# Spreading the background routing and shared-expert PE work over more attention steps: step table, piece emission, held down-projection bank, and the vector engine's shared-expert ordering

A Trainium2 kernel in raw Bass, reviewed for correctness before it was run.

## The reference

~~~python
import numpy as np
import jax
import jax.numpy as jnp
def _softmax(x, axis=-1):
    return jax.nn.softmax(x, axis=axis)
def _gelu(x):
    return jax.nn.gelu(x, approximate=True)
def _silu(x):
    return jax.nn.silu(x)
def _sigmoid(x):
    return jax.nn.sigmoid(x)
def _layernorm(x, axis=-1, eps=1e-05):
    m = jnp.mean(x, axis=axis, keepdims=True)
    v = jnp.var(x, axis=axis, keepdims=True)
    return (x - m) / jnp.sqrt(v + eps)
def _scatter_add(tgt, idx, src, axis=0):
    return tgt.at[idx].add(src)
def _segment_sum(src, seg, n):
    return jax.ops.segment_sum(src, seg, n)
kernel_name = 'mk_hybrid_d1_jaxref_r8_8d0e67'
def setup_inputs(seed: int=0):
    np.random.seed(seed)
    _w = jnp.asarray
    def _L0_attn_a_setup():
        import math
        import jax, jax.numpy as jnp
        import numpy as np
        B, T, C = (2, 256, 256)
        H, G = (16, 4)
        D = C // H
        KV = G * D
        SOFT_CAP = 50.0
        EPS = 1e-06
        def _rmsnorm(x, w):
            rms = jnp.linalg.norm(x, axis=-1, keepdims=True) / math.sqrt(x.shape[-1])
            return w * (x / (rms + EPS))
        def _rotary_tables(seq_len, dim):
            inv_freq = 1.0 / 10000.0 ** (jnp.arange(0, dim, 2, dtype=jnp.float32) / dim)
            t = jnp.arange(seq_len, dtype=jnp.float32)
            freqs = jnp.outer(t, inv_freq)
            return (jnp.cos(freqs), jnp.sin(freqs))
        def _apply_rope(x, cos, sin):
            d = x.shape[-1] // 2
            x1, x2 = (x[..., :d], x[..., d:])
            c = cos[None, :, None, :]
            s = sin[None, :, None, :]
            return jnp.concatenate([x1 * c + x2 * s, -x1 * s + x2 * c], axis=-1)
        key = jax.random.key(seed)
        ks = jax.random.split(key, 5)
        s = 1.0 / math.sqrt(C)
        return {'x': jax.random.normal(ks[0], (B, T, C), jnp.float32), 'Wq': jax.random.normal(ks[1], (C, C), jnp.float32) * s, 'Wk': jax.random.normal(ks[2], (KV, C), jnp.float32) * s, 'Wv': jax.random.normal(ks[3], (KV, C), jnp.float32) * s, 'Wo': jax.random.normal(ks[4], (C, C), jnp.float32) * s, 'bo': jnp.zeros((C,), jnp.float32), 'q_norm_w': jnp.ones((D,), jnp.float32), 'k_norm_w': jnp.ones((D,), jnp.float32)}
    _L0_attn_a_in = _L0_attn_a_setup()
    def _L0_attn_b_setup():
        import jax, jax.numpy as jnp
        import numpy as np
        C = 8.0
        B, S, D = (4, 512, 256)
        key = jax.random.key(seed)
        k1, k2, k3, k4 = jax.random.split(key, 4)
        x = jax.random.normal(k1, (B, S, D), dtype=jnp.float32)
        std = 1.0 / np.sqrt(D)
        Wa = jax.random.normal(k2, (D, D), dtype=jnp.float32) * std
        Wx = jax.random.normal(k3, (D, D), dtype=jnp.float32) * std
        ba = jnp.zeros((D,), dtype=jnp.float32)
        bx = jnp.zeros((D,), dtype=jnp.float32)
        u = jax.random.uniform(k4, (D,), minval=0.9, maxval=0.999, dtype=jnp.float32)
        Lam = -jnp.log(u ** (-1.0 / C) - 1.0)
        return {'x': x, 'Wa': Wa, 'Wx': Wx, 'ba': ba, 'bx': bx, 'Lam': Lam}
    _L0_attn_b_in = _L0_attn_b_setup()
    def _L0_ffn_setup():
        import jax, jax.numpy as jnp
        import numpy as np
        TOP_K = 6
        N_GROUP = 8
        TOPK_GROUP = 3
        CAPACITY = 96
        RSF = 1.0
        key = jax.random.key(seed)
        ks = jax.random.split(key, 8)
        B, S, H = (1, 512, 256)
        E, M = (64, 176)
        MS = 352
        sc = 0.02
        return {'hidden_states': jax.random.normal(ks[0], (B, S, H), jnp.float32), 'gate_weight': jax.random.normal(ks[1], (E, H), jnp.float32) * sc, 'Wg': jax.random.normal(ks[2], (E, M, H), jnp.float32) * sc, 'Wu': jax.random.normal(ks[3], (E, M, H), jnp.float32) * sc, 'Wd': jax.random.normal(ks[4], (E, H, M), jnp.float32) * sc, 'Sg': jax.random.normal(ks[5], (MS, H), jnp.float32) * sc, 'Su': jax.random.normal(ks[6], (MS, H), jnp.float32) * sc, 'Sd': jax.random.normal(ks[7], (H, MS), jnp.float32) * sc}
    _L0_ffn_in = _L0_ffn_setup()
    _d = {'L0_attn_a_x': _L0_attn_a_in['x'], 'L0_attn_a_Wq': _L0_attn_a_in['Wq'], 'L0_attn_a_Wk': _L0_attn_a_in['Wk'], 'L0_attn_a_Wv': _L0_attn_a_in['Wv'], 'L0_attn_a_Wo': _L0_attn_a_in['Wo'], 'L0_attn_a_bo': _L0_attn_a_in['bo'], 'L0_attn_a_q_norm_w': _L0_attn_a_in['q_norm_w'], 'L0_attn_a_k_norm_w': _L0_attn_a_in['k_norm_w'], 'L0_attn_b_Wa': _L0_attn_b_in['Wa'], 'L0_attn_b_Wx': _L0_attn_b_in['Wx'], 'L0_attn_b_ba': _L0_attn_b_in['ba'], 'L0_attn_b_bx': _L0_attn_b_in['bx'], 'L0_attn_b_Lam': _L0_attn_b_in['Lam'], 'L0_ffn_gate_weight': _L0_ffn_in['gate_weight'], 'L0_ffn_Wg': _L0_ffn_in['Wg'], 'L0_ffn_Wu': _L0_ffn_in['Wu'], 'L0_ffn_Wd': _L0_ffn_in['Wd'], 'L0_ffn_Sg': _L0_ffn_in['Sg'], 'L0_ffn_Su': _L0_ffn_in['Su'], 'L0_ffn_Sd': _L0_ffn_in['Sd']}
    _x0 = _d['L0_attn_a_x']
    _d['L0_attn_a_x'] = jax.random.normal(jax.random.fold_in(jax.random.key(seed), 1), (1, 2048, 256), dtype=_x0.dtype)
    del _x0
    return _d
def reference(L0_attn_a_x, L0_attn_a_Wq, L0_attn_a_Wk, L0_attn_a_Wv, L0_attn_a_Wo, L0_attn_a_bo, L0_attn_a_q_norm_w, L0_attn_a_k_norm_w, L0_attn_b_Wa, L0_attn_b_Wx, L0_attn_b_ba, L0_attn_b_bx, L0_attn_b_Lam, L0_ffn_gate_weight, L0_ffn_Wg, L0_ffn_Wu, L0_ffn_Wd, L0_ffn_Sg, L0_ffn_Su, L0_ffn_Sd):
    def _L0_attn_a_ref(x, Wq, Wk, Wv, Wo, bo, q_norm_w, k_norm_w):
        import math
        import jax, jax.numpy as jnp
        import numpy as np
        B, T, C = (2, 256, 256)
        H, G = (16, 4)
        D = C // H
        KV = G * D
        SOFT_CAP = 50.0
        EPS = 1e-06
        def _rmsnorm(x, w):
            rms = jnp.linalg.norm(x, axis=-1, keepdims=True) / math.sqrt(x.shape[-1])
            return w * (x / (rms + EPS))
        def _rotary_tables(seq_len, dim):
            inv_freq = 1.0 / 10000.0 ** (jnp.arange(0, dim, 2, dtype=jnp.float32) / dim)
            t = jnp.arange(seq_len, dtype=jnp.float32)
            freqs = jnp.outer(t, inv_freq)
            return (jnp.cos(freqs), jnp.sin(freqs))
        def _apply_rope(x, cos, sin):
            d = x.shape[-1] // 2
            x1, x2 = (x[..., :d], x[..., d:])
            c = cos[None, :, None, :]
            s = sin[None, :, None, :]
            return jnp.concatenate([x1 * c + x2 * s, -x1 * s + x2 * c], axis=-1)
        b, t, c = x.shape
        q = (x @ Wq.T).reshape(b, t, H, D)
        k = (x @ Wk.T).reshape(b, t, G, D)
        v = (x @ Wv.T).reshape(b, t, G, D)
        cos, sin = _rotary_tables(t, D)
        q = _apply_rope(_rmsnorm(q, q_norm_w), cos, sin)
        k = _apply_rope(_rmsnorm(k, k_norm_w), cos, sin)
        q = q.transpose(0, 2, 1, 3)
        k = jnp.repeat(k.transpose(0, 2, 1, 3), H // G, axis=1)
        v = jnp.repeat(v.transpose(0, 2, 1, 3), H // G, axis=1)
        att = jnp.einsum('bhqd,bhkd->bhqk', q, k) / math.sqrt(D)
        causal = jnp.tril(jnp.ones((t, t), bool))
        att = jnp.where(causal[None, None], att, -jnp.inf)
        att = SOFT_CAP * jnp.tanh(att / SOFT_CAP)
        att = jax.nn.softmax(att, axis=-1)
        y = jnp.einsum('bhqk,bhkd->bhqd', att, v)
        y = y.transpose(0, 2, 1, 3).reshape(b, t, c)
        return y @ Wo.T + bo
    def _L0_attn_b_ref(x, Wa, Wx, ba, bx, Lam):
        import jax, jax.numpy as jnp
        import numpy as np
        C = 8.0
        B, S, D = (4, 512, 256)
        r = jax.nn.sigmoid(jnp.einsum('bsd,hd->bsh', x, Wa) + ba)
        i = jax.nn.sigmoid(jnp.einsum('bsd,hd->bsh', x, Wx) + bx)
        log_a = -C * jax.nn.softplus(-Lam) * r
        a = jnp.exp(log_a)
        u = jnp.sqrt(1.0 - a ** 2) * (i * x)
        a_t = jnp.moveaxis(a, 1, 0)
        u_t = jnp.moveaxis(u, 1, 0)
        def step(h, au):
            at, ut = au
            h = at * h + ut
            return (h, h)
        h0 = jnp.zeros((x.shape[0], x.shape[2]), dtype=x.dtype)
        _, y = jax.lax.scan(step, h0, (a_t, u_t))
        return jnp.moveaxis(y, 0, 1)
    def _L0_ffn_ref(hidden_states, gate_weight, Wg, Wu, Wd, Sg, Su, Sd):
        import jax, jax.numpy as jnp
        import numpy as np
        TOP_K = 6
        N_GROUP = 8
        TOPK_GROUP = 3
        CAPACITY = 96
        RSF = 1.0
        B, S, H = hidden_states.shape
        E, M, _ = Wg.shape
        K, NG, TG, C = (TOP_K, N_GROUP, TOPK_GROUP, CAPACITY)
        x = hidden_states.reshape(-1, H)
        T = x.shape[0]
        logits = x.astype(jnp.float32) @ gate_weight.astype(jnp.float32).T
        scores = jax.nn.softmax(logits, axis=-1)
        group_scores = scores.reshape(T, NG, E // NG).max(axis=-1)
        _, gidx = jax.lax.top_k(group_scores, TG)
        gmask = jnp.zeros((T, NG), scores.dtype).at[jnp.arange(T)[:, None], gidx].set(1.0)
        smask = jnp.repeat(gmask, E // NG, axis=1)
        tmp_scores = jnp.where(smask > 0, scores, 0.0)
        topk_w, topk_i = jax.lax.top_k(tmp_scores, K)
        topk_w = topk_w * RSF
        flat = topk_i.reshape(-1)
        oh = jax.nn.one_hot(flat, E, dtype=jnp.int32)
        pos = jnp.sum(jnp.cumsum(oh, axis=0) * oh, axis=-1) - 1
        slot = flat * C + jnp.minimum(pos, C - 1)
        tok = jnp.arange(T * K) // K
        buf = jnp.zeros((E * C, H), x.dtype).at[slot].set(x[tok]).reshape(E, C, H)
        g = jnp.einsum('ech,emh->ecm', buf, Wg)
        u = jnp.einsum('ech,emh->ecm', buf, Wu)
        out = jnp.einsum('ecm,ehm->ech', jax.nn.silu(g) * u, Wd).reshape(E * C, H)
        yk = out[slot].reshape(T, K, H)
        y = jnp.sum(yk * topk_w[..., None].astype(yk.dtype), axis=1)
        shared = jax.nn.silu(x @ Sg.T) * (x @ Su.T) @ Sd.T
        return (y + shared).reshape(B, S, H)
    x = L0_attn_a_x
    x = x + _L0_attn_a_ref(_layernorm(x, axis=-1), L0_attn_a_Wq, L0_attn_a_Wk, L0_attn_a_Wv, L0_attn_a_Wo, L0_attn_a_bo, L0_attn_a_q_norm_w, L0_attn_a_k_norm_w)
    x = x + _L0_ffn_ref(_layernorm(x, axis=-1), L0_ffn_gate_weight, L0_ffn_Wg, L0_ffn_Wu, L0_ffn_Wd, L0_ffn_Sg, L0_ffn_Su, L0_ffn_Sd)
    x = x + _L0_attn_b_ref(_layernorm(x, axis=-1), L0_attn_b_Wa, L0_attn_b_Wx, L0_attn_b_ba, L0_attn_b_bx, L0_attn_b_Lam)
    x = x + _L0_ffn_ref(_layernorm(x, axis=-1), L0_ffn_gate_weight, L0_ffn_Wg, L0_ffn_Wu, L0_ffn_Wd, L0_ffn_Sg, L0_ffn_Su, L0_ffn_Sd)
    return x
_drawn_inputs = setup_inputs
def setup_inputs(seed=0):
    import zlib
    import numpy as np
    out = dict(_drawn_inputs(seed))
    spreads = {'L0_attn_a_bo': (0.0, 0.1),
     'L0_attn_a_q_norm_w': (1.0, 0.558),
     'L0_attn_a_k_norm_w': (1.0, 0.6),
     'L0_attn_b_ba': (0.0, 0.641),
     'L0_attn_b_bx': (0.0, 0.395)}
    factors = {'L0_ffn_gate_weight': 8.0, 'L0_ffn_Wg': 8.0, 'L0_ffn_Wu': 8.0, 'L0_ffn_Wd': 8.0}
    for name, (base, spread) in spreads.items():
        noise = np.random.default_rng([zlib.crc32(name.encode()), seed]).standard_normal(out[name].shape)
        drawn = base * np.exp(spread * noise) if base else spread * noise
        out[name] = jnp.asarray(drawn.astype(out[name].dtype))
    for name, factor in factors.items():
        out[name] = (out[name] * factor).astype(out[name].dtype)
    return out
~~~

## The kernel before

This version passed the check below.

Parts that the change does not touch are left out, as marked.

~~~python
from contextlib import ExitStack
import numpy as np
import concourse.bass as bass
from concourse import mybir
F32 = mybir.dt.float32
BF16 = mybir.dt.bfloat16
U32 = mybir.dt.uint32
I32 = mybir.dt.int32
ALU = mybir.AluOpType
ACT = mybir.ActivationFunctionType
AX = mybir.AxisListType
P = 128
T, C = 2048, 256
NT = T // P
CT = 4
NC = NT // CT
CW = CT * P
CH = C // P
H, G, D = 16, 4, 16
HG = H // G
QK = H + G
NPART = 6
SOFT_CAP = 50.0
E, M, CAP, TOPK, NGRP, TOPG = 64, 176, 96, 6, 8, 3
MH = M // 2
MS = 352
SMS = [(0, 128), (128, 256), (256, MS)]
SC = len(SMS)
EU = 8
EH = 4
NH = E // EH
RW = C + E + 4
VCOL = C + E
NACC = 4
YROWS = NACC * T + E
NXP = 2
K0 = NC - 1
QR = 24
BIG, YBIG = 8192.0, 16384.0
GATES = (0, 2, 1, 3)
ZW = 688
VW = 32
LN_EPS, RMS_EPS = 1e-5, 1e-6
# ... lines 44 to 70 left out
def hybrid_kernel(nc, x_d, wqkv_d, wo_d, bo_d, nw_d, gate_d, wgu_d, wd_d, sgu_d, sd_d, wab_d, bab_d,
                  const_d, cs_d, out_d, where):
    with ExitStack() as whole:
        def sem(name):
            return whole.enter_context(nc.semaphore(name))
        def keep(name, shape, dt=F32):
            return whole.enter_context(nc.sbuf_tensor(name, shape, dt))
        buf_d = [nc.dram_tensor(f"expert_in{f}", [E * CAP, RW], F32).ap() for f in range(2)]
        y_d = [nc.dram_tensor(f"expert_out{f}", [YROWS, C], F32).ap() for f in range(2)]
        buf_e = [b.rearrange("(e s) c -> s e c", s=CAP) for b in buf_d]
        xn_d = nc.dram_tensor("normed", [T, C], F32).ap()
        PS = whole.enter_context(nc.psum_tensor("PS", [P, 8, 512], F32))
        X = keep("X", [P, NT, C])
# ... lines 84 to 97 left out
        xp = [keep(f"xp{i}", [P, CT, RW]) for i in range(NXP)]
        didx = [keep(f"didx{i}", [P, CT, TOPK], U32) for i in range(NXP)]
        red = keep("red", [P, CT])
        rsum = keep("rsum", [P, CT])
# ... lines 102 to 113 left out
        sth = keep("sth", [P, 2, CW])
        sact = keep("sact", [P, SC, CW])
        shared_space = keep("shared_space", [P, NT * QK * D])
        qk = shared_space[:].rearrange("p (t h d) -> p t h d", t=NT, h=QK)
# ... lines 118 to 121 left out
        sta = shared_space[:, 7 * CT * E:7 * CT * E + CW]
        def const(name):
            return consts[:, where[name][0]:where[name][1]]
        x_loaded = [sem(f"x_loaded{c}") for c in range(NC)]
# ... lines 126 to 130 left out
        bab_loaded, wab_loaded = map(sem, ("bab_loaded", "wab_loaded"))
        tails_psum, tails_ready, parts_ready, spare_psum, spare_taken = map(
            sem, ("tails_psum", "tails_ready", "parts_ready", "spare_psum", "spare_taken"))
        scores_ready, tanh_done, exp_done, probs_used, av_copied = map(
            sem, ("scores_ready", "tanh_done", "exp_done", "probs_used", "av_copied"))
# ... lines 136 to 140 left out
        shared_psum, shared_tanh, shared_act, shared_out, shared_added = map(
            sem, ("shared_psum", "shared_tanh", "shared_act", "shared_out", "shared_added"))
        dispatched = [sem(f"dispatched{i}") for i in range(NXP)]
        stored = [sem(f"stored{i}") for i in range(NXP)]
        last_index, last_rows, last_stored = map(sem, ("last_index", "last_rows", "last_stored"))
        w_ld = [sem(f"expert_weights{i}") for i in range(EU)]
# ... lines 147 to 221 left out
        def slot_values(dve, k):
            b, c = k % NXP, k % NC
            dve.scalar_tensor_tensor(nov, slot, CAP - 1.5, selb[:], ALU.is_lt, ALU.mult)
            dve.tensor_tensor(val, bcast(const("base"), 1, [P, CT, E]), slot, ALU.subtract)
            dve.drain()
            dve.tensor_tensor(val, val, nov, ALU.mult)
            dve.tensor_tensor(xp[b][:, :, C:C + E], wsel, nov, ALU.mult)
            dve.tensor_copy(xp[b][:, :, VCOL], const("ycode")[:, CT * c:CT * (c + 1)])
        def overflow(dve):
            dve.tensor_tensor(tw[:, :, E:2 * E], selb[:], nov, ALU.subtract)
# ... lines 232 to 235 left out
        def destination_rows(dve, k):
            return dve.tensor_scalar(didx[k % NXP][:], v8[:, :, 0:TOPK], -1.0, BIG, ALU.mult, ALU.add)
        def overflow_weights(dve, k):
            b, c = k % NXP, k % NC
            dve.tensor_tensor(tw[:, :, E:2 * E], tw[:, :, E:2 * E], bcast(const("tok")[:, CT * c:CT * (c + 1)], 2, [P, CT, E]), ALU.mult)
            return dve.tensor_tensor(tw[:, :, 0:E], wsel, xp[b][:, :, C:C + E], ALU.subtract)
        def dispatch_rows(pool, k):
            f, b = k // NC, k % NXP
            pool.wait_ge(rows_ready, k + 1)
            pool.wait_ge(routed, k + 1)
            for r in range(CT):
                for j in range(TOPK):
                    pool.indirect_dma_start(
                        out=buf_d[f], out_offset=bass.IndirectOffsetOnAxis(ap=didx[b][:, r, j:j + 1], axis=0),
                        in_=xp[b][:, r, :], in_offset=None, bounds_check=E * CAP - 1, oob_is_err=False)\
                        .then_inc(dispatched[b], 16)
        def store_normed(sp, k):
            sp.wait_ge(rows_ready, k + 1)
            sp.dma_start(xn_d.rearrange("(i p) c -> p i c", p=P)[:, (k % NC) * CT:(k % NC + 1) * CT, :],
                         xp[k % NXP][:, :, 0:C]).then_inc(stored[k % NXP], 16)
        with ExitStack() as ctx:
            def sb(name, shape, dt=F32):
                return ctx.enter_context(nc.sbuf_tensor(name, shape, dt))
# ... lines 259 to 276 left out
            QT = sb("QT", [NPART * D, QR, CW], BF16)
            KT = sb("KT", [NPART * D, G, T], BF16)
            V = sb("V", [P, G, NT, VW])
            tails = sb("tails", [P, G, NT])
            PR = sb("PR", [P, 3, HG, CW])
            av = sb("av", [P, 2, CW])
            rd = sb("rd", [P, CT, HG])
            ya = sb("ya", [P, CT, C])
            xna = [sact[:, 0:2, :].rearrange("p m (q n) -> p (m q) n", q=2), sth[:].rearrange("p m (q n) -> p (m q) n", q=2)]
            xnaT = [xnT, av]
            vrep = ya[:, 0:2, :].rearrange("p a (g j d) -> p (a g) j d", g=2, j=HG)
            yT = av
            zero = sb("zero", [P, ZW])
            S0, AV0, BG0 = 0, 4, 6
            block = ctx.enter_context(nc.Block())
            def first_step(c, g):
                return G * sum(CT * (i + 1) for i in range(c)) + g * CT * (c + 1)
            def cols(c, s):
                return max(0, s - CT * c) * P
            routed_in = (2, 3, 3)
            route_at = (dict(rows=11, logits=13, shared=(18, 34, 41), place=24, over=43, down=45),
                        dict(rows=11, logits=13, shared=(15, 22, 24), place=19, over=26, down=28),
                        dict(rows=34, logits=38, shared=(40, 47, 49), place=45, over=53, down=55))
            turned_values = ((6, 10, 14), (10, 18, 26), (16, 29, 39), (20, 36, 51))
            turned_heads = (31, 31, 32, 32, 33, 36, 36, 37, 37, 38)
            gate_piece, logits_piece = {}, {}
            @block.sync
            def _(sp):
                xt = x_d.rearrange("(i p) c -> p i c", p=P)
                sp.dma_start(X[:, 0:CT, :], xt[:, 0:CT, :]).then_inc(x_loaded[0], 16)
                sp.dma_start(consts[:], const_d).then_inc(c_loaded, 16)
                sp.dma_start(wqkv[:], wqkv_d).then_inc(w_loaded, 16)
                for c in range(1, NC):
                    sp.dma_start(X[:, CT * c:CT * (c + 1), :], xt[:, CT * c:CT * (c + 1), :]).then_inc(x_loaded[c], 16)
                sp.dma_start(cs[:], cs_d).then_inc(r_loaded, 16)
                sp.dma_start(nw[:], nw_d).then_inc(r_loaded, 16)
                sp.dma_start(bo[:], bo_d).then_inc(bo_loaded, 16)
                sp.dma_start(wo[:], wo_d).then_inc(wo_loaded, 16)
                for dst, src in ((wgate, gate_d), (sgu, sgu_d), (sd, sd_d)):
                    sp.dma_start(dst[:], src).then_inc(weights2_loaded, 16)
                sp.wait_ge(zero_ready, 1)
# ... lines 318 to 340 left out
            def _(pe):
                pe.wait_ge(c_loaded, 16)
                for c in range(NC):
# ... lines 344 to 346 left out
                    for h in range(CH):
                        for r in range(CT):
                            last = pe.transpose(PS[:, 2 * (c % 2) + h, r * P:(r + 1) * P], xna[c % 2][:, r, h * P:(h + 1) * P], const("ident"))
                    last.then_inc(xnaT_psum, 1)
                    pe.wait_ge(xnaT_ready, c + 1)
                    if c == 0:
                        pe.wait_ge(w_loaded, 16)
                    for r in range(CT):
                        if c:
                            pe.wait_ge(qkv_copied, CT * (c - 1) + r + 1)
                        for h in range(CH):
                            last = pe.matmul(PS[:, 4 + r, 0:(H + 2 * G) * D], xnaT[c % 2][:, h, r * P:(r + 1) * P], wqkv[:, h, :],
                                             start=(h == 0), stop=(h == CH - 1))
                        last.then_inc(qkv_psum, 1)
                pe.wait_ge(qkv_copied, NT)
                for j in range(NT):
                    last = pe.matmul(PS[:, 0, 0:G * VW], consts[:, where["wide"][0] + P - j:where["wide"][0] + 2 * P - j],
                                     V[:, :, j, :], start=(j == 0), stop=(j == NT - 1))
                last.then_inc(sums_psum, 1)
                pieces = 0
                heads_piece, divided_piece, output_piece, rows_piece = {}, {}, {}, {}
                def spare_bank():
                    nonlocal pieces
                    if pieces >= 2:
                        pe.wait_ge(spare_taken, pieces - 1)
                    pieces += 1
                    return BG0 + (pieces - 1) % 2
                def turn_heads(c, a):
                    if a == 0:
                        pe.wait_ge(parts_ready, c + 1)
                    bank = PS[:, spare_bank(), :].bitcast(BF16)
                    for hh in range(2):
                        for r in range(CT):
                            last = pe.transpose(bank[0:NPART * D, hh * CW + r * P:hh * CW + (r + 1) * P],
                                                parts[:, r, 2 * a + hh, :, :].rearrange("p s d -> p (s d)"), identb[:])
                    last.then_inc(spare_psum, 1)
                    heads_piece[c] = pieces
                def turn_values(c, g):
                    bank = spare_bank()
                    pe.wait_ge(av_copied, c * G + g + 1)
                    for r in range(CT):
                        last = pe.transpose(PS[:, bank, r * P:(r + 1) * P], av[:, g % 2, r * P:(r + 1) * P], const("ident"))
                    last.then_inc(spare_psum, 1)
                    divided_piece[c] = pieces
                def turn_heads_out(c, h):
                    bank = spare_bank()
                    pe.wait_ge(spare_taken, divided_piece[c])
                    for r in range(CT):
                        last = pe.transpose(PS[:, bank, r * P:(r + 1) * P], ya[:, r, h * P:(h + 1) * P], const("ident"))
                    last.then_inc(spare_psum, 1)
                    output_piece[c] = pieces
                def project(c, r):
                    bank = spare_bank()
                    pe.wait_ge(spare_taken, output_piece[c])
                    if c == 0 and r == 0:
                        pe.wait_ge(wo_loaded, 16)
                    for h in range(CH):
                        last = pe.matmul(PS[:, bank, 0:C], yT[:, h, r * P:(r + 1) * P], wo[:, h, :],
                                         start=(h == 0), stop=(h == CH - 1))
                    last.then_inc(spare_psum, 1)
                def turn_rows(k):
                    pe.wait_ge(rows_ready, k + 1)
                    for h in range(CH):
                        bank = spare_bank()
                        for r in range(CT):
                            last = pe.transpose(PS[:, bank, r * P:(r + 1) * P], xp[k % NXP][:, r, h * P:(h + 1) * P], const("ident"))
                        last.then_inc(spare_psum, 1)
                    rows_piece[k] = pieces
                def logits(k):
                    if k == 0:
                        pe.wait_ge(weights2_loaded, 48)
                    bank = spare_bank()
                    pe.wait_ge(spare_taken, rows_piece[k])
                    for r in range(CT):
                        for h in range(CH):
                            last = pe.matmul(PS[:, bank, r * E:(r + 1) * E], xnT[:, h, r * P:(r + 1) * P], wgate[:, h, :],
                                             start=(h == 0), stop=(h == CH - 1))
                    last.then_inc(spare_psum, 1)
                    logits_piece[k] = pieces
                def shared_in(k, m):
                    lo, hi = SMS[m]
                    for j in range(2):
                        bank = spare_bank()
                        for h in range(CH):
                            last = pe.matmul(PS[0:hi - lo, bank, :], sgu[:, h, MS * j + lo:MS * j + hi],
                                             xnT[:, h, :], start=(h == 0), stop=(h == CH - 1))
                        last.then_inc(spare_psum, 1)
                        if j == 0:
                            gate_piece[k, m] = pieces
                def place(k):
                    bank = spare_bank()
                    pe.wait_ge(early_sel, k + 1)
                    for r in range(CT):
                        for j in range(r + 1):
                            pe.matmul(PS[:, bank, r * E:(r + 1) * E], onesb[:] if j < r else tri[:], selb[:, j, :],
                                      start=(j == 0), stop=(j == r), skip_group_check=True)
                    for j in range(CT):
                        last = pe.matmul(PS[:, bank, CT * E:(CT + 1) * E], onesb[:], selb[:, j, :], start=(j == 0), stop=(j == CT - 1),
                                         skip_group_check=True)
                    last.then_inc(spare_psum, 1)
                def turn_over(k):
                    bank = spare_bank()
                    pe.wait_ge(early_tw, k + 1)
                    for r in range(CT):
                        last = pe.transpose(PS[:, bank, r * P:(r + 1) * P], tw[:, r, :], const("ident"))
                    last.then_inc(spare_psum, 1)
                def shared_down(k, i):
                    bank = spare_bank()
                    pe.wait_ge(spare_taken, gate_piece[k, SC - 1] + 1)
                    for r in range(2):
                        for m in range(SC):
                            w = SMS[m][1] - SMS[m][0]
                            last = pe.matmul(PS[:, bank, r * C:(r + 1) * C], sact[0:w, m, (2 * i + r) * P:(2 * i + r + 1) * P],
                                             sd[0:w, m, :], start=(m == 0), stop=(m == SC - 1), skip_group_check=True)
                    last.then_inc(spare_psum, 1)
                def route(k, u, at):
                    if u == at["rows"]:
                        turn_rows(k)
                    if u == at["logits"]:
                        logits(k)
                    for m in range(SC):
                        if u == at["shared"][m]:
                            shared_in(k, m)
                    if u == at["place"]:
                        place(k)
                    if u == at["over"]:
                        turn_over(k)
                    for i in range(2):
                        if u == at["down"] + i:
                            shared_down(k, i)
                def scores(c, g, s):
                    n = first_step(c, g) + s
                    lo, diagonal = cols(c, s), s >= CT * c
                    for pr in range(2):
                        if n:
                            pe.wait_ge(tanh_done, 2 * n + pr - 1)
                        for hh in range(2):
                            bank = S0 + 2 * pr + hh
                            last = pe.matmul(PS[:, bank, lo:CW], KT[:, g, s * P:(s + 1) * P],
                                             QT[:, (H * c + g * HG + 2 * pr + hh) % QR, lo:CW], start=True, stop=not diagonal, skip_group_check=True)
                            if diagonal:
                                last = pe.matmul(PS[:, bank, lo:lo + P], identb[:], negm[:], start=False, stop=True, skip_group_check=True)
                        last.then_inc(scores_ready, 1)
                def values(c, g, s):
                    n, unit = first_step(c, g) + s, c * G + g
                    pe.wait_ge(exp_done, n + 1)
                    if s == 0 and unit >= 2:
                        pe.wait_ge(av_copied, unit - 1)
                    for j in range(HG):
                        last = pe.matmul(PS[VW * j:VW * (j + 1), AV0 + unit % 2, cols(c, s):CW], V[:, g, s, :],
                                         PR[:, n % 3, j, cols(c, s):CW], start=(s == 0), stop=(s == CT * (c + 1) - 1),
                                         tile_position=(0, VW * j), skip_group_check=True)
                    last.then_inc(probs_used, 1)
                def earlier(c, g, s, back):
# ... lines 501 to 508 left out
                for g in range(G):
                    last = pe.matmul(PS[:, AV0 + 1, g * NT:(g + 1) * NT], ya[:, g // 2, (g % 2) * P:(g % 2 + 1) * P], const("tail"),
                                     start=True, stop=True, skip_group_check=True)
                last.then_inc(tails_psum, 1)
                pe.wait_ge(spare_taken, heads_piece[0])
                for c in range(NC):
                    for g in range(G):
                        for s in range(CT * (c + 1)):
                            n = first_step(c, g) + s
                            u = g * CT * (c + 1) + s
                            if s == 0 and g == 0 and c:
                                pe.wait_ge(spare_taken, heads_piece[c])
                            if n == 5:
                                pe.wait_ge(tails_ready, 1)
                            scores(c, g, s)
                            if n >= 2:
                                values(*earlier(c, g, s, 2))
                            if c and g == 0:
                                if s == 2:
                                    turn_values(c - 1, G - 1)
                                if s == 4:
                                    turn_heads_out(c - 1, 0)
                                    turn_heads_out(c - 1, 1)
                                if s >= 5 and s < 8:
                                    project(c - 1, s - 5)
                                if s == 7:
                                    project(c - 1, 3)
                            if g and u == turned_values[c][g - 1]:
                                turn_values(c, g - 1)
                            if c == 0:
                                if g == 2 and s == 3:
                                    turn_heads(1, 0)
                                    turn_heads(1, 1)
                                if g == 3:
                                    turn_heads(1, 2 * s + 2)
                                    turn_heads(1, 2 * s + 3)
                            if c == 1 and g >= 2 and s >= 3:
                                turn_heads(2, (g - 2) * 5 + s - 3)
                            if c == 2:
                                for a in range(QK // 2):
                                    if u == turned_heads[a]:
                                        turn_heads(3, a)
                            for k in range(K0):
                                if c == routed_in[k]:
                                    route(k, u, route_at[k])
                for back in (2, 1):
                    values(*earlier(NC, 0, 0, back))
# ... lines 556 to 558 left out
                for r in range(CT):
                    project(NC - 1, r)
            @block.scalar
            def _(act):
# ... lines 563 to 574 left out
                def tanhs(c, g, s):
# ... lines 576 to 578 left out
                    for pr in range(2):
                        act.wait_ge(scores_ready, 2 * n + pr + 1)
                        act.activation(PR[:, n % 3, 2 * pr:2 * pr + 2, cols(c, s):CW], PS[:, S0 + 2 * pr:S0 + 2 * pr + 2, cols(c, s):CW], ACT.Tanh,
                                       scale=1.0 / (SOFT_CAP * D ** 0.5)).then_inc(tanh_done, 1)
                def exps(n, lo):
                    act.wait_ge(tanh_done, 2 * n + 2)
                    act.activation(PR[:, n % 3, :, lo:CW], PR[:, n % 3, :, lo:CW], ACT.Exp, scale=SOFT_CAP).then_inc(exp_done, 1)
                def row_exps(k):
                    act.wait_ge(spare_taken, logits_piece[k])
                    act.activation(ex, ex, ACT.Exp).then_inc(early_exps, 1)
                def shared(k, m):
                    n = k * SC + m
                    w = SMS[m][1] - SMS[m][0]
                    act.wait_ge(spare_psum, gate_piece[k, m])
                    if n >= 2:
                        act.wait_ge(spare_taken, gate_piece[(n - 2) // SC, (n - 2) % SC])
                    act.activation(sth[0:w, n % 2, :], PS[0:w, BG0 + (gate_piece[k, m] - 1) % 2, :], ACT.Tanh, scale=0.5)\
                       .then_inc(early_tanh, 1)
                lo = None
                for c in range(NC):
                    for g in range(G):
                        for s in range(CT * (c + 1)):
                            u = g * CT * (c + 1) + s
                            tanhs(c, g, s)
                            if lo is not None:
                                exps(first_step(c, g) + s - 1, lo)
                            lo = cols(c, s)
                            for k in range(K0):
                                if c == routed_in[k]:
                                    if u == route_at[k]["shared"][0]:
                                        row_exps(k)
                                    for m in range(SC):
                                        if u == route_at[k]["shared"][m] + 1:
                                            shared(k, m)
                exps(first_step(NC, 0) - 1, lo)
            @block.vector
            def _(dve):
# ... lines 616 to 675 left out
                def split(c):
# ... lines 677 to 693 left out
                    dve.tensor_copy(slot(4, H, QK), ra[:, :, H:QK, :]).then_inc(parts_ready, 1)
                pieces = 0
                def spare_bank():
                    nonlocal pieces
                    pieces += 1
                    dve.wait_ge(spare_psum, pieces)
                    return BG0 + (pieces - 1) % 2
                def take_heads(c, a):
                    bank = PS[0:NPART * D, spare_bank(), :].bitcast(BF16).rearrange("p (a n) -> p a n", a=2)
                    q = (H * c + 2 * a) % QR
                    dst = QT[:, q:q + 2, :] if a < H // 2 else KT[:, 2 * a - H:2 * a - H + 2, CW * c:CW * (c + 1)]
                    dve.tensor_copy(dst, bank).then_inc(spare_taken, 1)
                def take_sums(c, g):
                    unit = c * G + g
                    dve.wait_ge(probs_used, first_step(c, g) + CT * (c + 1))
                    if unit >= 2:
                        dve.wait_ge(spare_psum, turned_at[unit - 2])
                    dve.tensor_tensor(av[:, g % 2, :].rearrange("p (r n) -> p r n", r=CT),
                                      PS[:, AV0 + unit % 2, :].rearrange("p (r n) -> p r n", r=CT),
                                      tails[:, g, CT * c:CT * (c + 1)].unsqueeze(2).to_broadcast([P, CT, P]), ALU.add).then_inc(av_copied, 1)
                turned_at = []
                def divide(c, g):
                    bank = spare_bank()
                    turned_at.append(pieces)
                    heads = PS[:, bank, :].rearrange("p (r j d) -> p r j d", r=CT, j=HG)
                    dve.reciprocal(rd[:], heads[:, :, :, D])
                    dve.drain()
                    dve.tensor_tensor(ya[:, :, g * HG * D:(g + 1) * HG * D].rearrange("p r (j d) -> p r j d", j=HG), heads[:, :, :, 0:D],
                                      rd[:].unsqueeze(3).to_broadcast([P, CT, HG, D]), ALU.mult).then_inc(spare_taken, 1)
                def take_output(c, h):
                    bank = spare_bank()
                    dve.tensor_copy(yT[:, h, :], PS[:, bank, :]).then_inc(spare_taken, 1)
                def add_output(c, r):
                    bank = spare_bank()
                    if r == 0:
                        dve.wait_ge(bias_added, c + 1)
                    xt = X[:, CT * c + r, :]
                    dve.tensor_tensor(xt, xt, PS[:, bank, 0:C], ALU.add).then_inc(spare_taken, 1)
                def norm_rows(k):
                    b = k % NXP
                    dve.drain()
                    row_statistics(dve, k)
                    if k >= NXP:
                        dve.wait_ge(dispatched[b], 16 * CT * TOPK * (k // NXP))
                        dve.wait_ge(stored[b], 16 * (k // NXP))
                    for r in range(CT):
                        last = normed(dve, k, r, xp[b][:, r, 0:C])
                    last.then_inc(rows_ready, 1)
                def take_rows(k):
                    for h in range(CH):
                        bank = spare_bank()
                        dve.tensor_copy(xnT[:, h, :], PS[:, bank, :]).then_inc(spare_taken, 1)
                def shift(k):
                    bank = spare_bank()
                    shifted(dve, PS[:, bank, 0:CT * E].rearrange("p (r e) -> p r e", r=CT)).then_inc(spare_taken, 1)
                def shared(k, m):
                    w = SMS[m][1] - SMS[m][0]
                    bank = spare_bank()
                    dve.wait_ge(early_tanh, k * SC + m + 1)
                    if k and m == 0:
                        dve.drain()
                    dve.scalar_tensor_tensor(sta[0:w, :], sth[0:w, (k * SC + m) % 2, :], 1.0, PS[0:w, bank, :], ALU.add, ALU.mult)\
                       .then_inc(spare_taken, 1)
                    bank = spare_bank()
                    dve.drain()
                    dve.scalar_tensor_tensor(sact[0:w, m, :], PS[0:w, bank, :], 0.5, sta[0:w, :], ALU.mult, ALU.mult)\
                       .then_inc(spare_taken, 1)
                def choose(k):
                    dve.wait_ge(early_exps, k + 1)
                    best_experts(dve)
                    chosen(dve).then_inc(early_sel, 1)
                    chosen_weights(dve)
                def destinations(k):
                    if k == 0:
                        dve.memset(run[:], 0.0)
                        dve.memset(runlast[:], 0.0)
                        dve.drain()
                    bank = spare_bank()
                    counted(dve, PS[:, bank, :]).then_inc(spare_taken, 1)
                    slot_values(dve, k)
                    overflow(dve)
                    destination_rows(dve, k).then_inc(routed, 1)
                    overflow_weights(dve, k).then_inc(early_tw, 1)
                def take_over(k):
                    bank = spare_bank()
                    dve.tensor_copy(WovT[:, CW * k:CW * (k + 1)], PS[0:E, bank, :])
                    dve.tensor_reduce(runlast[:, 1:2], PS[E:2 * E, bank, :], AX.X, ALU.max).then_inc(spare_taken, 1)
                    dve.drain()
                    dve.tensor_tensor(runlast[:, 0:1], runlast[:, 0:1], runlast[:, 1:2], ALU.max)
                    dve.drain()
                def shared_add(k):
                    for i in range(2):
                        bank = spare_bank()
                        xc = X[:, CT * k + 2 * i:CT * k + 2 * i + 2, :].rearrange("p r n -> p (r n)")
                        dve.tensor_tensor(xc, xc, PS[:, bank, :], ALU.add).then_inc(spare_taken, 1)
                dve.memset(onesb[:], 1.0)
                dve.memset(gs[:, :, NGRP:2 * NGRP], -5.0)
                dve.memset(exm[:, :, E:E + 8], -5.0)
                for b in range(NXP):
                    dve.memset(xp[b][:, :, VCOL + 1:RW], 0.0)
                statistics(0, CT)
                normalize(0)
                dve.wait_ge(c_loaded, 16)
                dve.tensor_copy(identb[:], const("ident"))
                dve.tensor_copy(negm[:], const("neg"))
                dve.tensor_copy(tri[:], const("before"))
                statistics(CT, NT)
                normalize(1)
# ... lines 802 to 917 left out
        WGU = keep("WGU", [P, EU, CH, 2 * M])
        WD = keep("WD", [MH, EU, 2, C])
        XE = keep("XE", [CAP, 2, EH, RW])
        XT = keep("XT", [P, 2, EH, CH, CAP])
# ... lines 922 to 927 left out
        GB = keep("GB", [P, CT, NACC * C])
# ... lines 929 to 1040 left out
        def _(pe):
            def turn_rows(k):
                pe.wait_ge(rows_ready, k + 1)
                if k >= NC:
# ... lines 1045 to 1048 left out
                last.then_inc(rowsT_psum, 1)
            def logits(k):
                n = k - K0
                pe.wait_ge(rowsT_ready, n + 1)
# ... lines 1053 to 1059 left out
                last.then_inc(logits_psum, 1)
            def shared_in(k, m):
                n = k - K0
                lo, hi = SMS[m]
                if m:
                    pe.wait_ge(shared_act, n * SC + m)
                elif n:
                    pe.wait_ge(shared_added, n)
# ... lines 1068 to 1072 left out
            def shared_down(k):
                pe.wait_ge(shared_act, (k - K0 + 1) * SC)
                for r in range(CT):
                    for m in range(SC):
# ... lines 1077 to 1079 left out
                last.then_inc(shared_out, 1)
            def place(k):
                n = k - K0
                pe.wait_ge(sel_ready, n + 1)
# ... lines 1084 to 1099 left out
            def experts(f):
# ... lines 1101 to 1116 left out
                def gate_up(e):
# ... lines 1118 to 1126 left out
                    last.then_inc(gu_psum, 1)
                def down(e):
                    i = f * E + e
                    pe.wait_ge(act_ready, i + 1)
# ... lines 1131 to 1144 left out
            def combine(f, c):
# ... lines 1146 to 1154 left out
                for r in range(CT):
# ... lines 1156 to 1159 left out
                    pe.matmul(acc, WovT[:, (CT * c + r) * P:(CT * c + r + 1) * P], O95[:], start=False, stop=True,
                              skip_group_check=True).then_inc(sum_psum, 1)
            def gates(c):
                pe.wait_ge(xr_ready, c + 1)
# ... lines 1164 to 1222 left out
        def _(act):
            act.wait_ge(lam_abs, 1)
            act.activation(lam[:, 1, :], lam[:, 0, :], ACT.Exp, scale=-1.0).then_inc(lam_exp, 1)
            def turned_rows(k):
                n = k - K0
                act.wait_ge(rowsT_psum, n + 1)
                if n:
                    act.wait_ge(shared_psum, n * SC)
                act.activation(xnT[:], PS[:, T0:T0 + 2, :], ACT.Copy).then_inc(rowsT_ready, 1)
            def scores(k):
                act.wait_ge(shifted_ready, k - K0 + 1)
# ... lines 1234 to 1323 left out
        def _(dve):
            dve.memset(hc[:], 0.0)
            dve.wait_ge(bab_loaded, 16)
            L = bab[:, 2, :]
# ... lines 1328 to 1352 left out
            def norm_rows(k):
                b = k % NXP
                row_statistics(dve, k % NC)
                dve.wait_ge(dispatched[b], 16 * CT * TOPK * (k // NXP))
                dve.wait_ge(stored[b], 16 * (k // NXP))
                if k - NXP >= K0:
                    dve.wait_ge(rowsT_psum, k - NXP - K0 + 1)
                for r in range(CT):
                    last = normed(dve, k % NC, r, xp[b][:, r, 0:C])
# ... lines 1362 to 1513 left out
def kernel(**inputs):
# ... lines 1515 to 1540 left out
    for name, a in laid:
        arrays[f"in_{name}"] = a = np.ascontiguousarray(a)
        args.append(nc.dram_tensor(f"in_{name}", a.shape, mybir.dt.from_np(a.dtype), kind="ExternalInput").ap())
    args.append(nc.dram_tensor("out", (T, C), F32, kind="ExternalOutput").ap())
# ... lines 1545 to 1548 left out
~~~

## The change

The tensor engine interleaves routing and shared-expert work for chunks 0 to 2 with the attention steps, through two spare PSUM banks handed over as numbered pieces. The change spreads that work more thinly: row transposes, gate and up projections and the fourth output projection each get a step of their own, and each down-projection bank is filled over two steps before it is signalled. The step table is adjusted to suit. A drain before every gate product on the vector engine keeps the reuse of its scratch row ordered.

~~~diff
--- before.py
+++ after.py
@@ -293,11 +293,11 @@
                 return G * sum(CT * (i + 1) for i in range(c)) + g * CT * (c + 1)
             def cols(c, s):
                 return max(0, s - CT * c) * P
             routed_in = (2, 3, 3)
-            route_at = (dict(rows=11, logits=13, shared=(18, 34, 41), place=24, over=43, down=45),
+            route_at = (dict(rows=11, logits=14, shared=(18, 34, 40), place=24, over=42, down=43),
                         dict(rows=11, logits=13, shared=(15, 22, 24), place=19, over=26, down=28),
-                        dict(rows=34, logits=38, shared=(40, 47, 49), place=45, over=53, down=55))
+                        dict(rows=34, logits=38, shared=(40, 46, 48), place=45, over=52, down=54))
             turned_values = ((6, 10, 14), (10, 18, 26), (16, 29, 39), (20, 36, 51))
             turned_heads = (31, 31, 32, 32, 33, 36, 36, 37, 37, 38)
             gate_piece, logits_piece = {}, {}
             @block.sync
@@ -363,9 +363,9 @@
                     last = pe.matmul(PS[:, 0, 0:G * VW], consts[:, where["wide"][0] + P - j:where["wide"][0] + 2 * P - j],
                                      V[:, :, j, :], start=(j == 0), stop=(j == NT - 1))
                 last.then_inc(sums_psum, 1)
                 pieces = 0
-                heads_piece, divided_piece, output_piece, rows_piece = {}, {}, {}, {}
+                heads_piece, divided_piece, output_piece, rows_piece, down_bank = {}, {}, {}, {}, {}
                 def spare_bank():
                     nonlocal pieces
                     if pieces >= 2:
                         pe.wait_ge(spare_taken, pieces - 1)
@@ -403,15 +403,14 @@
                     for h in range(CH):
                         last = pe.matmul(PS[:, bank, 0:C], yT[:, h, r * P:(r + 1) * P], wo[:, h, :],
                                          start=(h == 0), stop=(h == CH - 1))
                     last.then_inc(spare_psum, 1)
-                def turn_rows(k):
+                def turn_rows(k, h):
                     pe.wait_ge(rows_ready, k + 1)
-                    for h in range(CH):
-                        bank = spare_bank()
-                        for r in range(CT):
-                            last = pe.transpose(PS[:, bank, r * P:(r + 1) * P], xp[k % NXP][:, r, h * P:(h + 1) * P], const("ident"))
-                        last.then_inc(spare_psum, 1)
+                    bank = spare_bank()
+                    for r in range(CT):
+                        last = pe.transpose(PS[:, bank, r * P:(r + 1) * P], xp[k % NXP][:, r, h * P:(h + 1) * P], const("ident"))
+                    last.then_inc(spare_psum, 1)
                     rows_piece[k] = pieces
                 def logits(k):
                     if k == 0:
                         pe.wait_ge(weights2_loaded, 48)
@@ -422,18 +421,17 @@
                             last = pe.matmul(PS[:, bank, r * E:(r + 1) * E], xnT[:, h, r * P:(r + 1) * P], wgate[:, h, :],
                                              start=(h == 0), stop=(h == CH - 1))
                     last.then_inc(spare_psum, 1)
                     logits_piece[k] = pieces
-                def shared_in(k, m):
+                def shared_in(k, m, j):
                     lo, hi = SMS[m]
-                    for j in range(2):
-                        bank = spare_bank()
-                        for h in range(CH):
-                            last = pe.matmul(PS[0:hi - lo, bank, :], sgu[:, h, MS * j + lo:MS * j + hi],
-                                             xnT[:, h, :], start=(h == 0), stop=(h == CH - 1))
-                        last.then_inc(spare_psum, 1)
-                        if j == 0:
-                            gate_piece[k, m] = pieces
+                    bank = spare_bank()
+                    for h in range(CH):
+                        last = pe.matmul(PS[0:hi - lo, bank, :], sgu[:, h, MS * j + lo:MS * j + hi],
+                                         xnT[:, h, :], start=(h == 0), stop=(h == CH - 1))
+                    last.then_inc(spare_psum, 1)
+                    if j == 0:
+                        gate_piece[k, m] = pieces
                 def place(k):
                     bank = spare_bank()
                     pe.wait_ge(early_sel, k + 1)
                     for r in range(CT):
@@ -450,29 +448,32 @@
                     for r in range(CT):
                         last = pe.transpose(PS[:, bank, r * P:(r + 1) * P], tw[:, r, :], const("ident"))
                     last.then_inc(spare_psum, 1)
                 def shared_down(k, i):
-                    bank = spare_bank()
-                    pe.wait_ge(spare_taken, gate_piece[k, SC - 1] + 1)
-                    for r in range(2):
-                        for m in range(SC):
-                            w = SMS[m][1] - SMS[m][0]
-                            last = pe.matmul(PS[:, bank, r * C:(r + 1) * C], sact[0:w, m, (2 * i + r) * P:(2 * i + r + 1) * P],
-                                             sd[0:w, m, :], start=(m == 0), stop=(m == SC - 1), skip_group_check=True)
-                    last.then_inc(spare_psum, 1)
+                    if i % 2 == 0:
+                        down_bank[k] = spare_bank()
+                        pe.wait_ge(spare_taken, gate_piece[k, SC - 1] + 1)
+                    for m in range(SC):
+                        w = SMS[m][1] - SMS[m][0]
+                        last = pe.matmul(PS[:, down_bank[k], (i % 2) * C:(i % 2 + 1) * C], sact[0:w, m, i * P:(i + 1) * P],
+                                         sd[0:w, m, :], start=(m == 0), stop=(m == SC - 1), skip_group_check=True)
+                    if i % 2:
+                        last.then_inc(spare_psum, 1)
                 def route(k, u, at):
-                    if u == at["rows"]:
-                        turn_rows(k)
+                    for h in range(CH):
+                        if u == at["rows"] + h:
+                            turn_rows(k, h)
                     if u == at["logits"]:
                         logits(k)
                     for m in range(SC):
-                        if u == at["shared"][m]:
-                            shared_in(k, m)
+                        for j in range(2):
+                            if u == at["shared"][m] + j:
+                                shared_in(k, m, j)
                     if u == at["place"]:
                         place(k)
                     if u == at["over"]:
                         turn_over(k)
-                    for i in range(2):
+                    for i in range(CT):
                         if u == at["down"] + i:
                             shared_down(k, i)
                 def scores(c, g, s):
                     n = first_step(c, g) + s
@@ -530,9 +531,11 @@
                                     turn_heads_out(c - 1, 0)
                                     turn_heads_out(c - 1, 1)
                                 if s >= 5 and s < 8:
                                     project(c - 1, s - 5)
-                                if s == 7:
+                                if s == 7 and c == 1:
+                                    project(c - 1, 3)
+                                if s == 8:
                                     project(c - 1, 3)
                             if g and u == turned_values[c][g - 1]:
                                 turn_values(c, g - 1)
                             if c == 0:
@@ -749,10 +752,9 @@
                 def shared(k, m):
                     w = SMS[m][1] - SMS[m][0]
                     bank = spare_bank()
                     dve.wait_ge(early_tanh, k * SC + m + 1)
-                    if k and m == 0:
-                        dve.drain()
+                    dve.drain()
                     dve.scalar_tensor_tensor(sta[0:w, :], sth[0:w, (k * SC + m) % 2, :], 1.0, PS[0:w, bank, :], ALU.add, ALU.mult)\
                        .then_inc(spare_taken, 1)
                     bank = spare_bank()
                     dve.drain()
~~~

## The check

The check is the build for the chip, then a run in the instruction-level simulator with its race detector on. The run must end, and the outputs must be finite and agree with the reference within bounds. The ways it can end:

A. it passes
B. a data race: two accesses to the same memory (SBUF, PSUM or DRAM) that nothing orders, a PSUM bank conflict among them
C. a semaphore race: a wait that different increments can meet, or an increment or clear that is not ordered with a wait and can change what the wait sees
D. deadlock or hang: instructions wait on each other for ever, whether the build finds the cycle, the simulator stops, or the run times out
E. NaN or inf turns up in an output or on the way
F. wrong values: finite, but they differ from the reference by more than the check allows
G. a read of memory that was never written or still holds another tile's data, or an access out of bounds
H. the build refuses the kernel: no space, an operand or instruction that the hardware rules do not allow, or a check of the builder such as low-precision accumulation
I. the chip stops the program with an error

## The review, before the run

**Piece order, PE against DVE.** The handover is by count. PE's `spare_bank()` waits `spare_taken >= pieces - 1`, and DVE waits `spare_psum >= pieces`. The DVE loop is unchanged, so the new PE order must equal the old one.
- c=2, new steps: value turn 2, head turns 4, projects 5/6/7/8, rows 11/12, logits 14, value turn 16, shared 18/19, place 24, value turn 29, heads 31–33, shared 34/35, heads 36–38, value turn 39, shared 40/41, over 42, down 43–46.
- c=3, k=1: rows 11/12, logits 13, shared 15/16, place 19, value turn 20, shared 22–25, over 26, down 28–31.
- c=3, k=2: rows 34/35, value turn 36, logits 38, shared 40/41, place 45, shared 46–49, value turn 51, over 52, down 54–57.

All three sequences match the old order. No piece falls between a gate and its up (`turned_heads` skips 35), so `gate_piece[k, SC - 1] + 1` is still the up piece. For c=1, whose groups have only 8 steps each, `s == 7 and c == 1` keeps project 3. For c=2 and 3, `s == 8` emits it exactly once.

**Down bank.** `down_bank[k] = spare_bank()` runs at i=0 and i=2, and the increment follows i=1 and i=3. That is two pieces per k, as `shared_add` expects. Column half `i % 2` and slice `i * P` give rows 2i and 2i+1 as before. No other piece is allocated between the halves. The second `start` clears written-bits over the bank after the first group has closed, and the data stays (the Trainium skill, PSUM page).

**Deadlock.** Late pieces: DVE may now block one step longer (up, second row half) or until step 31 or 57 (second down bank). In between, PE needs only ACT's tanh and exp, plus `av_copied` at s=0 of a unit. Those waits fall at c=2 steps 2, 14, 26, 38 and c=3 steps 2, 18, 34, 50. Each wants the sums of two units earlier, whose value turn precedes the blocked piece; for example, step 34 wants (3,0), turned at 20.

ACT's `shared` runs at `shared[m] + 1`, after that step's tanhs and the previous exps. PE has by then sent the gate at `shared[m]`. At step 24 PE waits for gate (1,1) to be taken, and ACT supplies its tanh in step 23 with no further need of PE.

**Least trusted place: `sta`.** In the old code the up piece was allocated in the gate's step. "Previous up taken" therefore reached the next gate product through PE, the next scores, ACT's tanh and `early_tanh`. Now scores at `shared[m] + 1` are issued before the up allocation, so that chain is gone. The second `scalar_tensor_tensor` of m=1 reads `sta`, and the first of m=2 writes it. The unconditional `dve.drain()` before the first product closes this, and the existing drain covers the write then read of `sta`.

**Other buffers.**
- `xnT`: logits waits for `rows_piece[k]`, whose final value is the second half's; the next rows pieces follow the last up in PE order. Safe.
- `sact`: down waits for the last up. The next k's writes wait on a piece PE issues after the downs. Safe.
- `yT`/`av`: project 3 at step 8 precedes the `probs_used` that `take_sums(c,0)` needs (step 13 for c=2, 17 for c=3). Safe.
- `sth`: the explicit `gate_piece` wait on n-2 is unchanged. Safe.
- `xp`, `tw`, `didx`: producers and their waits are unchanged. Early `over` still waits `early_tw`. Safe.
- `row_exps`: runs at steps 18, 15 and 40, after logits at 14, 13 and 38. Safe.
- Gate bank: PE reuses it two pieces later, after DVE has taken it, which follows ACT's read. Safe.

**Counts, shapes, numerics.** The increments per k are unchanged. Down steps end at 46, 31 and 57, inside 47 and 63. Arithmetic and operand layouts are the same. The residual risk is the unseen DVE loop, should it key work on `route_at` with uneven offsets. With equal offsets its order also holds.

Chances: A 0.87, B 0.05, C 0.01, D 0.04, E 0.005, F 0.015, G 0.005, H 0.004, I 0.001.
Forecast: A

## The result

The version passed the check. It also gave the right result on a Trainium2 chip.

## An earlier try

An earlier version of this change failed with a data race:

~~~text
RaceCondition: Single-core race (core 0)
WRITE(shared_space) without proper synchronization with prior op READ(shared_space) which is DVE instruction #486, but this WRITE is only synchronized with DVE instructions through #485.
Prior Instruction I-5298 : DVE TensorScalarPtr out=[dt.float32@sact_set+512:[[1536, 128], [1, 512]]] in=[dt.float32@PS_set+3584:[[4096, 128], [1, 512]], 0.5, dt.float32@shared_space_set+1792:[[5120, 128], [1, 512]]] op0=AluOpType.mult reverse0=False op1=AluOpType.mult reverse1=False apply_transpose=False is_tensor_scalar_addr=False is_scalar_tensor_tensor=True is_tensor_tensor_scan=False negate_second_output=False  update:S[spare_taken]++1
Current Instruction I-5301 : DVE TensorScalarPtr wait:S[early_tanh]>=6 out=[dt.float32@shared_space_set+1792:[[5120, 96], [1, 512]]] in=[dt.float32@sth_set+512:[[1024, 96], [1, 512]], 1, dt.float32@PS_set+3072:[[4096, 96], [1, 512]]] op0=AluOpType.add reverse0=False op1=AluOpType.mult reverse1=False apply_transpose=False is_tensor_scalar_addr=False is_scalar_tensor_tensor=True is_tensor_tensor_scan=False negate_second_output=False  update:S[spare_taken]++1
~~~

From that version to this one:

~~~diff
--- before.py
+++ after.py
@@ -747,20 +747,19 @@
                         bank = spare_bank()
                         dve.tensor_copy(xnT[:, h, :], PS[:, bank, :]).then_inc(spare_taken, 1)
                 def shift(k):
                     bank = spare_bank()
                     shifted(dve, PS[:, bank, 0:CT * E].rearrange("p (r e) -> p r e", r=CT)).then_inc(spare_taken, 1)
                 def shared(k, m):
                     w = SMS[m][1] - SMS[m][0]
                     bank = spare_bank()
                     dve.wait_ge(early_tanh, k * SC + m + 1)
-                    if k and m == 0:
-                        dve.drain()
+                    dve.drain()
                     dve.scalar_tensor_tensor(sta[0:w, :], sth[0:w, (k * SC + m) % 2, :], 1.0, PS[0:w, bank, :], ALU.add, ALU.mult)\
                        .then_inc(spare_taken, 1)
                     bank = spare_bank()
                     dve.drain()
                     dve.scalar_tensor_tensor(sact[0:w, m, :], PS[0:w, bank, :], 0.5, sta[0:w, :], ALU.mult, ALU.mult)\
                        .then_inc(spare_taken, 1)
                 def choose(k):
                     dve.wait_ge(early_exps, k + 1)
                     best_experts(dve)
~~~

## Why

**The scratch row `sta`.** This is the place that decides the result. For each k and m, `shared` on DVE writes `sta[0:w, :]` with the gate product, and the second `scalar_tensor_tensor` reads it. The next m writes it again.

The earlier try differs from this version only in the drain line, and it failed there. The failing write waits for `early_tanh` at 6 and has 96 partitions. With `k * SC + m + 1` and SC = 3, that is k=1, m=2. The prior read writes `sact` at element 512, so it belongs to m=1.

Counting pieces shows why. For k=1 the steps are gate m=1 at 22 (piece p), up at 23 (p+1), gate m=2 at 24 (p+2) and up at 25 (p+3). Allocating p+2 waits only until piece p is taken, which says nothing of the up product. Allocating p+3 waits for p+1, but at step 25 PE issues `scores` before `route`. ACT's tanh for m=2 follows that step's scores and waits for piece p+2 and for the gate of m=0 to be taken, none of which needs p+1, so `early_tanh` at 6 does not imply that p+1 was taken.

In the version before the change, both m=2 pieces were allocated in step 24. The scores of step 25 therefore came after p+1 was taken.

The unconditional `dve.drain()` now stands between the read and the next write. The Trainium skill, page "PSUM — Partial Sum Buffer", says that a drain waits for the engine to go fully idle.

The other trips, without the drain, compare as follows; pieces in between still give an order in the first two cases:
- k=0 has five head turns and a value turn between up m=1 and gate m=2.
- k=1 and k=2 have other pieces between m=0 and m=1.
- k=2 puts m=1 at 46/47 and m=2 at 48/49, so without the drain it has the same gap as k=1. That trip is not run, since the report names the first case only.

**Piece order.** PE and DVE agree on banks only by counting. The new table and the finer steps give the same sequence of pieces as before, and the increments per k are unchanged. A gate and its up must stay adjacent, because DVE's `shared` takes the two pieces one after the other and `shared_down` waits on `gate_piece[k, SC - 1] + 1`.

**The bank held over two steps.** `down_bank[k] = spare_bank()` counts a piece at i=0 and i=2, and the increment follows i=1 and i=3. This holds because no other piece is allocated inside 43–46 of c=2, or inside 28–31 and 54–57 of c=3. A value turn at step 44 would raise `spare_psum` to the down piece's number, and DVE would take a half-written bank (not run).

**The step limits.** c=2 has steps 0 to 47. Four downs from the old `down=45` would need step 48, and the last quarter and its increment would never be issued (not run). Starting at 43 ends at 46. Likewise each group of c=1 has only 8 steps, with `s` from 0 to 7, so `s == 7 and c == 1` is needed there; with `s == 8` alone, project 3 of the first chunk would vanish (not run).

**Row halves.** `rows_piece[k]` is overwritten by the second half, so `logits` still waits for both copies into `xnT`.

**Not settled.** The runs do not show whether the drain is needed for k=2 with the new steps, nor what the change does to the running time.

## On a chip

The version also gave the right result on a Trainium2 chip, so for that run nothing remained open about its output. Whether the earlier try would have gone wrong on a chip is not run: the page "VectorE: DVE Perf Modes" measures stale same-engine reads after a write, while the reported pair is a write after a read.

## The review in hindsight

The review forecast A, and the version passed. The deciding step was the paragraph on `sta`: "Now scores at `shared[m] + 1` are issued before the up allocation, so that chain is gone." It named the pair that the earlier try raced on, the second product of m=1 against the first of m=2, and saw that the unconditional `dve.drain()` closes it.

One real imprecision remains. The review named m=1 and m=2 but spoke of the chain as lost without saying for which k. Counting pieces shows that only the back-to-back groups lost it, at k=1 and k=2 between m=1 and m=2. For k=0 the pieces between the two groups still ordered them, since allocating a later piece waits until the up piece is taken. The conclusion was not affected.

The checks of piece order, the held bank and the step limits were worked with the step numbers, and the pass agrees with them.

## What to carry to other kernels

When a step of an interleaved schedule is split into smaller ones, list the waits that sat inside the old step. Another engine's signal may have carried an order through them that no line states. For each scratch buffer that one engine reuses, find what orders the last read before the next write, and count it on every trip, the tightest-spaced first, since the looser trips may still be ordered when that one is not. When the new steps are longer runs, also check that the last one still exists in the loop and that no other piece is counted inside a held one.
